# A change to a kernel

A Trainium2 kernel in raw Bass. Each change is traced through the code before it is run; then its result is given, and at the end why.

## The inputs

From the reference program:

~~~python
kernel_name = 'mk_seq_preln_d2_jaxref_r4_fa5cc8'
~~~

The reference program's inputs, by name, type and shape:

~~~text
L0_attn_hidden_states: float32 [16, 512, 256]
L0_attn_w_q: float32 [256, 256]
L0_attn_w_k: float32 [256, 256]
L0_attn_w_v: float32 [256, 256]
L0_attn_w_o: float32 [256, 256]
L0_ffn_fast_b: float32 [16, 16]
L0_ffn_w_fc: float32 [1024, 256]
L0_ffn_w_proj: float32 [256, 1024]
L0_ffn_u: float32 [1024, 16]
L0_ffn_v: float32 [16, 256]
L0_ffn_gate: float32 []
L1_attn_qkv_w: float32 [768, 256]
L1_attn_qkv_b: float32 [768]
L1_attn_out_w: float32 [256, 256]
L1_attn_out_b: float32 [256]
L1_ffn_W_in: float32 [2040, 256]
L1_ffn_b_in: float32 [2040]
L1_ffn_W_out: float32 [256, 2040]
~~~

## The kernel

This version passes the check below. Parts that the changes do not touch are left out, as marked.

~~~python
import concourse.bass as bass
from concourse import mybir
from contextlib import ExitStack
import numpy as np
F32 = mybir.dt.float32
F16 = mybir.dt.float16
ACT = mybir.ActivationFunctionType
ALU = mybir.AluOpType
AX = mybir.AxisListType
P = 128
B, S, D = 16, 512, 256
T = S // P
KD = D // P
H = 16
HD = D // H
HH = P // HD
G = 4
NG = H // G
QSCALE = HD ** -0.5
BLK = 256
F0 = 1024
M0 = F0 // P
PAR, DEPTH = 8, 7
NODES = 2 ** (DEPTH + 1) - 1
INNER = 2 ** DEPTH - 1
LEAVES = NODES - INNER
EPS = 1e-5
RANK = 16
HI, LO = 0, 1
QPART = [HI, HI, LO]
KPART = [HI, LO, HI]
SLOTS = len(QPART)
WS = 64.0
MROW = 96
NMR = 3 * (S // BLK)
KROWS = MROW + NMR
PAIR = 2
PAIRS = B // PAIR
PHASES = 8
ATT = {0: 0, 1: 1, 4: 2, 5: 3}
NATT = len(ATT)
UPD = 6
UNITS = PAIR * M0
TREES = PAIR * PAR
LEAD = {0: 5, 1: 6, 4: 5, 5: 6}
AHEAD = 15
NORM_AT = {11: 0, 12: 1, 13: 2, 15: 3}
LAST_MAX = H - 1 - LEAD[0]
T_AT, QK0_AT, V_AT, QK1_AT = LAST_MAX + 1, LAST_MAX + 2, LAST_MAX + 3, H - 1
def build(nc, t, out):
    ctx = ExitStack()
    with ctx:
        def sb(name, shape, dt=F32):
            return ctx.enter_context(nc.sbuf_tensor(name, shape, dt))
        def sem(name):
            return ctx.enter_context(nc.semaphore(name))
        x = [sb(f"x{q}", [P, T, D]) for q in range(PAIR)]
        h = sb("h", [P, T, D])
        hT = [sb(f"hT{i}", [P, 2, KD, S], F16) for i in range(PAIR)]
        wq = [sb(f"wq{l}", [P, 2, KD, D], F16) for l in range(2)]
        wk = [sb(f"wk{l}", [P, 2, KD, D], F16) for l in range(2)]
        wv = [sb(f"wv{l}", [P, 2, KD, D], F16) for l in range(2)]
        wo = [sb(f"wo{l}", [P, 2, KD, D], F16) for l in range(2)]
        wfc = sb("wfc", [P, 2, KD, F0], F16)
        wpt = sb("wpt", [P, M0, D], F16)
        sclb = sb("sclb", [P, D])
        win = sb("win", [P, 2, KD, PAR, NODES], F16)
        wout = sb("wout", [P, 2, PAR, 2, D], F16)
        bqk = sb("bqk", [P, 4])
        bv = sb("bv", [P, 1, D])
        bo = sb("bo", [P, D])
        bin_ = sb("bin_", [P, PAR, 2])
        binw = sb("binw", [P, PAR, 2])
        anc = sb("anc", [INNER, NODES], F16)
        thr = sb("thr", [P, 2])
        idf = sb("idf", [P, P])
        idb = sb("idb", [P, P], F16)
        gate = sb("gate", [P, 1])
        qst = sb("qst", [P, H, S], F16)
        kst = sb("kst", [P, H, S], F16)
        qk = sb("qk", [P, 2, S])
        parts = sb("parts", [P, 2, 4, S], F16)
        vn = sb("vn", [P, 2, T, H, 2 * HD])
        probs = sb("probs", [P, 2, T, G, S])
        oT = sb("oT", [P, NG, S])
        nmax = sb("nmax", [P, 2, T, 2, 2])
        nres = sb("nres", [P, 2, T, 2, 2])
        npart = sb("npart", [P, 2, T, 3, 2, 2], F16)
        nrow = sb("nrow", [2 * NMR, 2, S], F16)
        rden = sb("rden", [P, T, H])
        stats = sb("stats", [P, T, 6])
        mean = sb("mean", [P, T])
        dif = sb("dif", [P, T])
        vpe = sb("vpe", [P, T])
        rstd = sb("rstd", [P, T])
        mhalf = sb("mhalf", [P, T])
        zero = sb("zero", [P, T, 2, 2])
        pr = probs[:].rearrange("p a b c s -> p (a b c) s")
        rr = pr[:, 0:4, :]
        r2 = pr[:, 4:8, :]
        rhi = pr[:, 8:12, :].bitcast(F16).rearrange("p a (b s) -> p (a b) s", b=2)
        rlo = pr[:, 12:16, :].bitcast(F16).rearrange("p a (b s) -> p (a b) s", b=2)
        scaled = pr[:, 16:17, :].rearrange("p a s -> p (a s)")
        actv = pr[:, 0:4, :].rearrange("p (a b) s -> p a b s", a=2)
        masked = pr[:, 4:8, :].rearrange("p (a b) s -> p a b s", a=2)
        mhi = pr[:, 8:10, :].bitcast(F16).rearrange("p a (b s) -> p a b s", b=2)
        mlo = pr[:, 10:12, :].bitcast(F16).rearrange("p a (b s) -> p a b s", b=2)
        dec = pr[:, 12:13, :].bitcast(F16).rearrange("p o (a s) -> p (o a) s", a=2)
        def flat(lo, hi):
            return pr[:, lo:hi, :].rearrange("p a s -> p (a s)")
        wabs, tgt, tlt, scl, hlf, nhl = flat(0, 4), flat(4, 8), flat(8, 12), flat(12, 14), flat(14, 16), flat(16, 18)
        fbs, uTs, vs, g1 = flat(18, 19)[0:RANK, 0:RANK], flat(19, 21)[0:RANK], flat(21, 22)[0:RANK, 0:D], flat(22, 24)[0:RANK]
        raw_attn = flat(24, 32).rearrange("p (w k n) -> p w k n", w=8, k=KD)
        raw_fc = oT[:].rearrange("p a s -> p (a s)").rearrange("p (k n) -> p k n", k=KD)
        raw_in = qst[:].rearrange("p a s -> p (a s)").bitcast(F32)[:, 0:KD * PAR * NODES].rearrange("p (k n) -> p k n", k=KD)
        raw_out = kst[:].rearrange("p a s -> p (a s)").bitcast(F32).rearrange("p (a l e) -> p a l e", a=PAR, l=2)
        raw_pr = vn[:].rearrange("p a t h d -> p (a t h d)")[:, 0:M0 * D].rearrange("p (k n) -> p k n", k=M0)
        onesf, onesp = h[:, 0, 0:P], h[:, 1, 0:P]
        ps = ctx.enter_context(nc.psum_tensor("ps", [P, 8, S], F32))
        bank = [ps[:, i, :] for i in range(8)]
        w_in = sem("w_in")
        abs_done = sem("abs_done")
        mean_ps = sem("mean_ps")
        tern = sem("tern")
        g1_ps = sem("g1_ps")
        g1_sb = sem("g1_sb")
        low_ps = sem("low_ps")
        ones_set = sem("ones_set")
        pool_set = sem("pool_set")
        w_hi = sem("w_hi")
        w_lo = sem("w_lo")
        stack_zero = sem("stack_zero")
        krows_in = sem("krows_in")
        x_in = [sem(f"x_in{q}") for q in range(PAIR)]
        ln_stats = sem("ln_stats")
        ln_mv = sem("ln_mv")
        ln_rstd = sem("ln_rstd")
        ln_h = sem("ln_h")
        hT_ps = sem("hT_ps")
        hT_hi = sem("hT_hi")
        hT_lo = sem("hT_lo")
        xb_done = sem("xb_done")
        qk_ps = sem("qk_ps")
        v_ps = sem("v_ps")
        qk_sb = sem("qk_sb")
        qk_hi = sem("qk_hi")
        qk_lo = sem("qk_lo")
        v_sb = sem("v_sb")
        stack = [sem("stack0"), sem("stack1")]
        max_ps = sem("max_ps")
        max_rd = sem("max_rd")
        msplit = sem("msplit")
        mrow_ps = sem("mrow_ps")
        mrow_sb = sem("mrow_sb")
        mstack = [sem("mstack0"), sem("mstack1")]
        exp_ps = sem("exp_ps")
        exp_rd = sem("exp_rd")
        pv_step = sem("pv_step")
        oT_sb = sem("oT_sb")
        nat_ps = sem("nat_ps")
        rden_sb = sem("rden_sb")
        attn_sb = sem("attn_sb")
        aT_ps = sem("aT_ps")
        aT_hi = sem("aT_hi")
        aT_lo = sem("aT_lo")
        proj_ps = sem("proj_ps")
        acc_ps = sem("acc_ps")
        x_upd = sem("x_upd")
        fc_ps = sem("fc_ps")
        relu_rd = sem("relu_rd")
        sq = sem("sq")
        sq_hi = sem("sq_hi")
        sq_lo = sem("sq_lo")
        scl_mul = sem("scl_mul")
        vn_set = sem("vn_set")
        lg_ps = sem("lg_ps")
# ... lines 177 to 200 left out
        ALL_IN = 16 * (len(loads) - PAIR)
# ... lines 202 to 208 left out
        TERN = 17
        def head_at(ph, i):
            return bank[(2 if ph in (0, PHASES - 1) else 0) + i]
        def max_at(ph, e, tt):
            if ph % 2 == 0 and e < LEAD[ph]:
                return bank[tt % 2]
            return bank[(0, 1, 7)[(e % 2 * (T + 1) + tt) % 3]]
        def mrow_at(ph, p):
            if p == H // 2 - 1:
                return bank[7].bitcast(F16)
            return bank[2 + p if ph % 2 == 0 and p < 2 else 1].bitcast(F16)
        HID = [m if m < 2 else 2 + m % 2 for m in range(UNITS)]
        def tree_summed(eng, b, a, leaf):
            if a % PAR == PAR - 1 and leaf == 1:
                eng.wait_ge(acc_ps, b * (4 * T) + (3 + a // PAR) * T)
            else:
                eng.wait_ge(out_used, b * (PAIR * (2 * PAR - 1)) + (2 * a + leaf + 1 - a // PAR))
# ... lines 226 to 233 left out
            def load(b, q, wrap):
                sp.wait_ge(y_out[q], b * 16 + 16)
                sp.dma_start(x[q][:], t["x"][bass.ds(wrap * PAIR + q, 1)].rearrange("o (t p) d -> p (o t) d", p=P)).then_inc(x_in[q], 16)
            def stack_up(m):
                for hf in range(2):
                    for part in (HI, LO):
                        for c, (dst, slots) in enumerate(((qst, QPART), (kst, KPART))):
                            sp.wait_ge((qk_hi, qk_lo)[part], m * 4 + (2 * hf + c + 1))
                            for s in range(SLOTS):
                                if slots[s] == part:
                                    sp.dma_start(dst[s * HD:(s + 1) * HD, hf * HH:(hf + 1) * HH, :],
                                                 parts[:, part, 2 * hf + c, :]).then_inc(stack[hf], 16)
# ... lines 246 to 263 left out
        def _(pool):
# ... lines 265 to 268 left out
            def rstd_of(b, ph):
                pool.wait_ge(ln_mv, (b * PHASES + ph) * 7 + 7)
                nc.gpsimd.tensor_tensor(rstd[:], vpe[:], mhalf[:], ALU.pow).then_inc(ln_rstd, 1)
            def qk_low(n, c):
                pool.wait_ge(qk_sb, n * 4 + (c + 1))
                nc.gpsimd.tensor_tensor(parts[:, LO, c, :], qk[:, c % 2, :], parts[:, HI, c, :], ALU.subtract).then_inc(qk_lo, 1)
# ... lines 275 to 304 left out
            with pool.Fori(0, PAIRS) as b:
# ... lines 306 to 308 left out
                for m in range(UNITS):
                    pool.wait_ge(relu_rd, b * UNITS + (m + 1))
                    if m >= 4:
                        pool.wait_ge(sq_lo, b * UNITS + (m - 3))
                    nc.gpsimd.tensor_tensor(r2[:, m % 4, :], rr[:, m % 4, :], rr[:, m % 4, :], ALU.mult).then_inc(sq, 1)
                    if m == M0 + 3:
                        rstd_of(b, 4)
# ... lines 316 to 341 left out
        def _(act):
# ... lines 343 to 348 left out
            for i, (raw, hi, lo) in enumerate(w_parts):
                if i == len(w_parts) - 1:
                    act.wait_ge(tern, TERN)
                nc.scalar.activation(hi, raw, ACT.Copy, scale=WS).then_inc(w_hi, 1)
            def hT_high(b, ph):
                for k in range(KD):
                    act.wait_ge(hT_ps, (b * PHASES + ph) * KD + (k + 1))
                    nc.scalar.activation(hT[ph % 2][:, HI, k, :], head_at(ph, k), ACT.Copy).then_inc(hT_hi, 1)
            def qk_read(b, ph, c):
                n, l = b * NATT + ATT[ph], ph // 4
                act.wait_ge(qk_ps, n * 4 + (c + 1))
                scale = (1.0 if c % 2 else QSCALE) / WS
                bias = bqk[:, c:c + 1] if l else 0.0
                nc.scalar.activation(parts[:, HI, c, :], head_at(ph, c % 2), ACT.Identity, scale=scale, bias=bias).then_inc(qk_hi, 1)
                if c >= 2:
                    act.wait_ge(qk_lo, n * 4 + (c - 1))
                nc.scalar.activation(qk[:, c % 2, :], head_at(ph, c % 2), ACT.Identity, scale=scale, bias=bias).then_inc(qk_sb, 1)
            def values(b, ph):
                n = b * NATT + ATT[ph]
                for j in range(2):
                    act.wait_ge(v_ps, n * 2 + (j + 1))
                    nc.scalar.activation(vn[:, ph % 2, 2 * j:2 * j + 2, :, 0:HD].rearrange("p t a d -> p (t a) d"),
                                         head_at(ph, j).rearrange("p (a d) -> p a d", d=HD), ACT.Copy, scale=1.0 / WS).then_inc(v_sb, 2)
            def mrow_read(b, ph, p):
                n = b * NATT + ATT[ph]
                act.wait_ge(mrow_ps, n * (H // 2) + (p + 1))
                if p >= 2:
                    act.wait_ge(mstack[p % 2], n * (4 * 16) + 16 * (p // 2))
                nc.scalar.activation(nrow[:, p % 2, :], mrow_at(ph, p)[0:2 * NMR, 0:S], ACT.Copy).then_inc(mrow_sb, 1)
            def attention(b, ph):
                n = b * NATT + ATT[ph]
                for s in range(H + G + 1):
                    p = (s + LEAD[ph] - 1) // 2 - 1
                    if (s + LEAD[ph]) % 2 == 1 and p < H // 2:
                        mrow_read(b, ph, p)
                    if s == T_AT + 1:
                        hT_high(b, ph + 1)
                    if ph + 1 in ATT:
                        for c in {QK0_AT + 1: (0, 1), QK1_AT + 1: (2, 3)}.get(s, ()):
                            qk_read(b, ph + 1, c)
                        if s == V_AT + 1 and ph == 0:
                            values(b, ph + 1)
                        if s == AHEAD + 3:
                            mrow_read(b, ph + 1, 0)
                    if s % G == 0 and s >= 2 * G:
                        g = s // G - 2
                        act.wait_ge(pv_step, n * (4 * NG) + 4 * (g + 1))
                        nc.scalar.activation(oT[:, g, :], bank[6], ACT.Copy).then_inc(oT_sb, 1)
                    for hf in range(2):
                        if s < H:
                            g = s // G
                            if s % G == 0 and hf == 0 and g >= 2:
                                act.wait_ge(pv_step, n * (4 * NG) + 4 * (g - 1))
                            act.wait_ge(exp_ps, n * (2 * H) + (2 * s + hf + 1))
                            nc.scalar.activation(probs[:, g % 2, 2 * hf:2 * hf + 2, s % G, :],
                                                 ps[:, 2 + 2 * hf:4 + 2 * hf, :], ACT.Exp).then_inc(exp_rd, 1)
                if ph + 1 in ATT:
                    mrow_read(b, ph + 1, 1)
                for k in range(KD):
                    act.wait_ge(aT_ps, n * KD + (k + 1))
                    nc.scalar.activation(hT[ph % 2][:, HI, k, :], bank[2 + k], ACT.Copy).then_inc(aT_hi, 1)
            def send(b, q):
                act.wait_ge(y_sb, b * (PAIR * T) + (q + 1) * T)
                act.dma_start(out[bass.ds(b * PAIR + q, 1)].rearrange("o (t p) d -> p (o t) d", p=P), x[q][:]).then_inc(y_out[q], 16)
            hT_high(0, 0)
            qk_read(0, 0, 0)
            qk_read(0, 0, 1)
            values(0, 0)
            qk_read(0, 0, 2)
            qk_read(0, 0, 3)
            mrow_read(0, 0, 0)
            with act.Fori(0, PAIRS) as b:
                attention(b, 0)
                attention(b, 1)
                def square_high(m):
                    act.wait_ge(sq, b * UNITS + (m + 1))
                    nc.scalar.activation(rhi[:, m % M0, :], r2[:, m % 4, :], ACT.Copy).then_inc(sq_hi, 1)
                for m in range(UNITS):
                    act.wait_ge(fc_ps, b * UNITS + (m + 1))
                    if m >= 4:
                        act.wait_ge(sq, b * UNITS + (m - 3))
                    nc.scalar.activation(rr[:, m % 4, :], bank[HID[m]], ACT.Relu, scale=1.0 / WS).then_inc(relu_rd, 1)
                    if m >= 2:
                        square_high(m - 2)
                    if m == 3:
                        hT_high(b, 3)
                    if m == M0 + 4:
                        hT_high(b, 4)
                    if m == M0 + 5:
                        qk_read(b, 4, 0)
                        qk_read(b, 4, 1)
                square_high(UNITS - 2)
                square_high(UNITS - 1)
                qk_read(b, 4, 2)
                qk_read(b, 4, 3)
                mrow_read(b, 4, 0)
                attention(b, 4)
                attention(b, 5)
                for a in range(TREES):
                    for leaf, rows in ((1, LEAVES), (0, INNER)):
                        if leaf:
                            act.wait_ge(lg_ps, b * (2 * TREES) + (2 * a + 2))
                            if a >= 2:
                                act.wait_ge(masked_sb, b * (2 * TREES) + 2 * (a - 1))
                        else:
                            act.wait_ge(dec_sb, b * TREES + (a + 1))
                        nc.scalar.activation(actv[0:rows, a % 2, leaf, :], bank[leaf][0:rows], ACT.Silu, scale=1.0 / WS,
                                             bias=bin_[0:rows, a % PAR, leaf:leaf + 1]).then_inc(lg_act, 1)
                    if a == PAR - 1:
                        hT_high(b, 7)
                    if a == PAR + 2:
                        send(b, 0)
                    if a == TREES - 4:
                        hT_high(b + 1, 0)
                    if a == TREES - 3:
                        qk_read(b + 1, 0, 0)
                        qk_read(b + 1, 0, 1)
                    if a == TREES - 2:
                        values(b + 1, 0)
                    if a == TREES - 1:
                        qk_read(b + 1, 0, 2)
                        qk_read(b + 1, 0, 3)
                    for leaf, rows in ((0, INNER), (1, LEAVES)):
                        act.wait_ge(masked_sb, b * (2 * TREES) + (2 * a + leaf + 1))
                        if a >= 2:
                            tree_summed(act, b, a - 2, leaf)
                        nc.scalar.activation(mhi[0:rows, a % 2, leaf, :], masked[0:rows, a % 2, leaf, :], ACT.Copy).then_inc(mhi_sb, 1)
                send(b, 1)
                mrow_read(b + 1, 0, 0)
            for q in range(PAIR):
                act.wait_ge(y_out[q], 16 * PAIRS + 16)
        @block.vector
        def _(dve):
            dve.wait_ge(w_in, ALL_IN)
            nc.vector.memset(onesf, 1.0 / D).then_inc(ones_set, 1)
            nc.vector.memset(onesp, 1.0 / F0).then_inc(ones_set, 1)
            nc.vector.tensor_scalar_mul(bqk[:, 0:4:2], bqk[:, 0:4:2], QSCALE).then_inc(ones_set, 1)
            nc.vector.tensor_scalar_mul(binw[:], bin_[:], WS).then_inc(ones_set, 1)
            step = 0
            def bitlinear(w, K, N, src, seen):
                nonlocal step
                wf = w
                v3 = lambda a: a[:, 0:K * N].rearrange("p (k n) -> p k n", k=K)
                bc = lambda a: a[:, 0:N].rearrange("p (o n) -> p o n", o=1).to_broadcast([P, K, N])
                dve.wait_ge(mean_ps, seen)
                for ins in (
                    lambda: nc.vector.tensor_scalar_max(scl[:, 0:N], src, 1e-5),
                    lambda: nc.vector.tensor_scalar_mul(hlf[:, 0:N], scl[:, 0:N], 0.5),
                    lambda: nc.vector.tensor_scalar_mul(nhl[:, 0:N], scl[:, 0:N], -0.5),
# ... lines 498 to 501 left out
                    lambda: nc.vector.tensor_tensor(wf, wf, v3(tgt), ALU.add),
                    lambda: nc.vector.tensor_tensor(wf, wf, bc(scl), ALU.mult),
                ):
                    ins().then_inc(tern, 1)
# ... lines 506 to 508 left out
            K, N = M0, D
            v3 = lambda a: a[:, 0:K * N].rearrange("p (k n) -> p k n", k=K)
            bc = lambda a: a[:, 0:N].rearrange("p (o n) -> p o n", o=1).to_broadcast([P, K, N])
            dve.wait_ge(mean_ps, 3)
            nc.vector.tensor_scalar_max(sclb[:], bank[2][:, 0:D], 1e-5).then_inc(tern, 1)
            dve.wait_ge(tern, step + 1)
            nc.vector.tensor_scalar_mul(hlf[:, 0:N], sclb[:], 0.5).then_inc(tern, 1)
            nc.vector.tensor_scalar_mul(nhl[:, 0:N], sclb[:], -0.5).then_inc(tern, 1)
            dve.wait_ge(tern, step + 3)
            nc.vector.tensor_tensor(v3(tgt), raw_pr, bc(hlf), ALU.is_gt).then_inc(tern, 1)
            nc.vector.tensor_tensor(v3(tlt), raw_pr, bc(nhl), ALU.is_lt).then_inc(tern, 1)
            dve.wait_ge(tern, step + 5)
            nc.vector.tensor_tensor(wpt[:], v3(tgt), v3(tlt), ALU.subtract).then_inc(tern, 1)
            step += 6
            dve.wait_ge(tern, step)
            nc.vector.memset(vn[:], 1.0).then_inc(vn_set, 1)
            for k in range(KD):
                dve.wait_ge(low_ps, 2 * (k + 1))
                nc.vector.scalar_tensor_tensor(
                    raw_fc[:, k, :], ps[:, [0, 6][k]:[0, 6][k] + 2, :].rearrange("p a s -> p (a s)"), gate[:, 0:1],
                    raw_fc[:, k, :], ALU.mult, ALU.add).then_inc(tern, 1)
                step += 1
            assert step == TERN
            dve.wait_ge(tern, step)
            for i, (raw, hi, lo) in enumerate(w_parts):
                dve.wait_ge(w_hi, i + 1)
                nc.vector.scalar_tensor_tensor(lo, raw, WS, hi, ALU.mult, ALU.subtract).then_inc(w_lo, 1)
            dve.wait_ge(w_lo, len(w_parts))
            for st in (qst, kst):
                nc.vector.memset(st[32:64, :, :], 0.0).then_inc(stack_zero, 1)
                nc.vector.memset(st[64:MROW, :, :], 0.0).then_inc(stack_zero, 1)
            def stats_of(q, tt):
                nc.vector.bn_stats(stats[:, tt, :], x[q][:, tt, :]).then_inc(ln_stats, 1)
            def arrived(b, q):
                dve.wait_ge(x_in[q], b * 16 + 16)
                for tt in range(T):
                    stats_of(q, tt)
            def norm_step(b, ph, step):
                m = b * PHASES + ph
                even, odd = stats[:, :, 0:3], stats[:, :, 3:6]
                if step == 0:
                    dve.wait_ge(ln_stats, m * T + T)
                    nc.vector.tensor_tensor(mean[:], even[:, :, 1], odd[:, :, 1], ALU.add).then_inc(ln_mv, 1)
                    nc.vector.tensor_tensor(dif[:], even[:, :, 1], odd[:, :, 1], ALU.subtract).then_inc(ln_mv, 1)
                    nc.vector.tensor_tensor(vpe[:], even[:, :, 2], odd[:, :, 2], ALU.add).then_inc(ln_mv, 1)
                if step == 1:
                    dve.wait_ge(ln_mv, m * 7 + 3)
                    nc.vector.tensor_scalar(mean[:], mean[:], 0.5, None, ALU.mult).then_inc(ln_mv, 1)
                    nc.vector.tensor_tensor(dif[:], dif[:], dif[:], ALU.mult).then_inc(ln_mv, 1)
                    nc.vector.tensor_scalar(vpe[:], vpe[:], 1.0 / D, EPS, ALU.mult, ALU.add).then_inc(ln_mv, 1)
                if step == 2:
                    dve.wait_ge(ln_mv, m * 7 + 6)
                    nc.vector.scalar_tensor_tensor(vpe[:], dif[:], 0.25, vpe[:], ALU.mult, ALU.add).then_inc(ln_mv, 1)
                if step == 3:
                    dve.wait_ge(ln_rstd, m + 1)
                    for tt in range(T):
                        nc.vector.tensor_scalar(h[:, tt, :], x[ph % 2][:, tt, :], mean[:, tt:tt + 1], rstd[:, tt:tt + 1],
                                                ALU.subtract, ALU.mult).then_inc(ln_h, 1)
            def normalise(b, ph):
                for step in range(4):
                    norm_step(b, ph, step)
            def hT_low(b, ph):
                for k in range(KD):
                    dve.wait_ge(hT_hi, (b * PHASES + ph) * KD + (k + 1))
                    nc.vector.tensor_tensor(hT[ph % 2][:, LO, k, :], head_at(ph, k), hT[ph % 2][:, HI, k, :], ALU.subtract).then_inc(hT_lo, 1)
            def residual(b, ph, tt, ffn):
                if ffn:
                    dve.wait_ge(acc_ps, b * (4 * T) + ((ph - 2) * T + tt + 1))
                    given, scale = scaled[:, tt % 2 * D:(tt % 2 + 1) * D], 1.0
                    nc.vector.tensor_tensor(given, bank[4 + tt][:, 0:D], sclb[:], ALU.mult).then_inc(scl_mul, 1)
                    dve.wait_ge(scl_mul, b * (2 * T) + ((ph - 2) * T + tt + 1))
                else:
                    dve.wait_ge(proj_ps, (b * NATT + ATT[ph]) * 2 + (tt // 2 + 1))
                    given, scale = bank[4 + tt // 2][:, tt % 2 * D:(tt % 2 + 1) * D], 1.0 / WS
                nc.vector.scalar_tensor_tensor(x[ph % 2][:, tt, :], given, scale, x[ph % 2][:, tt, :], ALU.mult, ALU.add).then_inc(x_upd, 1)
                dve.wait_ge(x_upd, b * (UPD * T) + (ph * T + tt + 1))
                stats_of(ph % 2, tt)
            def values(b, ph):
                n = b * NATT + ATT[ph]
                for tt in range(T):
                    if tt % 2 == 0:
                        dve.wait_ge(v_ps, n * 2 + (tt // 2 + 1))
                    sv = head_at(ph, tt // 2)[:, tt % 2 * D:(tt % 2 + 1) * D].rearrange("p (a d) -> p a d", d=HD)
                    nc.vector.scalar_tensor_tensor(vn[:, ph % 2, tt, :, 0:HD], sv, 1.0 / WS, bv[:, 0, :].rearrange("p (a d) -> p a d", d=HD),
                                                   ALU.mult, ALU.add).then_inc(v_sb, 1)
            def maxima(b, ph, e):
                n, l, p = b * NATT + ATT[ph], ph // 4, e // 2
                if e % 2 == 0 and p >= 2:
                    dve.wait_ge(msplit, n * (4 * (H // 2)) + 4 * (p - 1))
                for tt in range(T):
                    dve.wait_ge(max_ps, n * (H * T) + (T * e + tt + 1))
                    if l == 0:
                        nc.vector.tensor_reduce(nmax[:, p % 2, tt, :, e % 2], max_at(ph, e, tt).rearrange("p (a s) -> p a s", s=BLK),
                                                AX.X, ALU.max, negate=True).then_inc(max_rd, 1)
                    else:
                        nc.vector.tensor_reduce(nmax[:, p % 2, tt, 0, e % 2:e % 2 + 1], max_at(ph, e, tt),
                                                AX.X, ALU.max, negate=True).then_inc(max_rd, 1)
            def attention(b, ph):
                n = b * NATT + ATT[ph]
                for e in range(LEAD[ph], H):
                    maxima(b, ph, e)
                    if e == min(NORM_AT) - 1 and ph == 0:
                        arrived(b, 1)
                    if e in NORM_AT:
                        norm_step(b, ph + 1, NORM_AT[e])
                hT_low(b, ph + 1)
                if ph + 1 in ATT:
                    if ph // 4 == 1:
                        values(b, ph + 1)
                    for e in range(LEAD[ph + 1] - 1):
                        maxima(b, ph + 1, e)
                for tt in range(T):
                    nat = bank[4 + tt % 2].rearrange("p (a c) -> p a c", c=2 * HD)
                    dve.wait_ge(nat_ps, n * T + (tt + 1))
                    nc.vector.reciprocal(rden[:, tt, :], nat[:, :, HD]).then_inc(rden_sb, 1)
                    dve.wait_ge(rden_sb, n * T + (tt + 1))
                    nc.vector.tensor_tensor(h[:, tt, :].rearrange("p (a d) -> p a d", d=HD), nat[:, :, 0:HD],
                                            rden[:, tt, :].rearrange("p (a o) -> p a o", o=1).to_broadcast([P, H, HD]),
                                            ALU.mult).then_inc(attn_sb, 1)
                for k in range(KD):
                    dve.wait_ge(aT_hi, n * KD + (k + 1))
                    nc.vector.tensor_tensor(hT[ph % 2][:, LO, k, :], bank[2 + k], hT[ph % 2][:, HI, k, :], ALU.subtract).then_inc(aT_lo, 1)
                if ph + 1 in ATT:
                    maxima(b, ph + 1, LEAD[ph + 1] - 1)
                if ph // 4 == 1:
                    dve.wait_ge(xb_done, b * PAIR + (ph % 2 + 1))
                for tt in range(T):
                    residual(b, ph, tt, False)
            def output(b, q):
                for tt in range(T):
                    dve.wait_ge(acc_ps, b * (4 * T) + ((2 + q) * T + tt + 1))
                    nc.vector.scalar_tensor_tensor(x[q][:, tt, :], bank[4 + tt][:, 0:D], 1.0 / WS, x[q][:, tt, :],
                                                   ALU.mult, ALU.add).then_inc(y_sb, 1)
            arrived(0, 0)
            normalise(0, 0)
            hT_low(0, 0)
            for e in range(LEAD[0]):
                maxima(0, 0, e)
            with dve.Fori(0, PAIRS) as b:
                attention(b, 0)
                attention(b, 1)
                def square_low(c):
                    dve.wait_ge(sq_hi, b * UNITS + (c + 1))
                    nc.vector.tensor_tensor(rlo[:, c % M0, :], r2[:, c % 4, :], rhi[:, c % M0, :], ALU.subtract).then_inc(sq_lo, 1)
                normalise(b, 3)
                for c in range(UNITS):
                    square_low(c)
                    if c == 0:
                        hT_low(b, 3)
                    if c == M0:
                        for tt in range(T):
                            residual(b, 2, tt, True)
                        normalise(b, 4)
                    if c == M0 + 2:
                        hT_low(b, 4)
                    if c == M0 + 4:
                        values(b, 4)
                maxima(b, 4, 0)
                maxima(b, 4, 1)
                for tt in range(T):
                    residual(b, 3, tt, True)
                    if tt < 3:
                        maxima(b, 4, tt + 2)
                attention(b, 4)
                attention(b, 5)
                for a in range(TREES):
                    dve.wait_ge(lg_ps, b * (2 * TREES) + (2 * a + 1))
                    if a >= 2:
                        dve.wait_ge(sel_ps, b * (2 * TREES) + 2 * (a - 1))
                    nc.vector.tensor_scalar(dec[0:INNER, a % 2, :], bank[0][0:INNER], binw[0:INNER, a % PAR, 0:1], 0.0,
                                            ALU.add, ALU.is_gt).then_inc(dec_sb, 1)
                    if a == PAR - 1:
                        hT_low(b, 7)
                    if a == TREES - 4:
                        hT_low(b + 1, 0)
                    for leaf, rows in ((0, INNER), (1, LEAVES)):
                        dve.wait_ge(sel_ps, b * (2 * TREES) + (2 * a + leaf + 1))
                        dve.wait_ge(lg_act, b * (2 * TREES) + (2 * a + 2))
                        if a >= 2:
                            dve.wait_ge(mlo_sb, b * (2 * TREES) + (2 * (a - 2) + leaf + 1))
                        nc.vector.scalar_tensor_tensor(
                            masked[0:rows, a % 2, leaf, :], bank[2 + leaf][0:rows], thr[0:rows, leaf:leaf + 1],
                            actv[0:rows, a % 2, leaf, :], ALU.is_equal, ALU.mult).then_inc(masked_sb, 1)
                    if a == 3:
                        normalise(b, 7)
                    if a == PAR + 1:
                        output(b, 0)
                    if a == TREES - 5:
                        arrived(b + 1, 0)
                        normalise(b + 1, 0)
                for e in range(2):
                    maxima(b + 1, 0, e)
                output(b, 1)
                for e in range(2, LEAD[0]):
                    maxima(b + 1, 0, e)
        @block.tensor
        def _(pe):
            mm = nc.tensor.matmul
            pe.wait_ge(w_in, ALL_IN)
            pe.wait_ge(ones_set, 4)
            pe.wait_ge(abs_done, 1)
            for j in range(2):
                for k in range(KD):
                    i = mm(bank[j], onesf, wabs[:, k * F0 + j * S:k * F0 + (j + 1) * S], start=k == 0, stop=k == KD - 1)
                i.then_inc(mean_ps, 1)
            pe.wait_ge(abs_done, 2)
            for k in range(M0):
                i = mm(bank[2][:, 0:D], onesp, wabs[:, k * D:(k + 1) * D], start=k == 0, stop=k == M0 - 1)
            i.then_inc(mean_ps, 1)
            for j in range(2):
                mm(bank[4 + j][0:RANK], fbs, uTs[:, j * S:(j + 1) * S], start=True, stop=True).then_inc(g1_ps, 1)
            pe.wait_ge(g1_sb, 1)
            pe.wait_ge(tern, 1)
            for k in range(KD):
                for j in range(2):
                    mm(bank[[0, 6][k] + j], vs[:, k * P:(k + 1) * P], g1[:, j * S:(j + 1) * S],
                       start=True, stop=True).then_inc(low_ps, 1)
            pe.wait_ge(w_lo, len(w_parts))
            pe.wait_ge(krows_in, 16)
            def product(out_ps, w, hf, width, src, before=None, moving=None):
                for k in range(KD):
                    for i, (a, c) in enumerate(((HI, HI), (LO, HI), (HI, LO))):
                        if before:
                            before(k, i)
                        if moving is None:
                            ins = mm(out_ps, w[:, a, k, hf:hf + width], src[:, c, k, :], start=k + i == 0, stop=k == KD - 1 and i == 2)
                        else:
                            ins = mm(out_ps, src[:, c, k, hf:hf + P], w[:, a, k, :], start=k + i == 0, stop=k == KD - 1 and i == 2)
                return ins
            def transposed(b, ph):
                m = b * PHASES + ph
                for tt in range(T):
                    pe.wait_ge(ln_h, m * T + (tt + 1))
                    for k in range(KD):
                        ins = nc.tensor.transpose(head_at(ph, k)[:, tt * P:(tt + 1) * P], h[:, tt, k * P:(k + 1) * P], idf[:])
                        if tt == T - 1:
                            ins.then_inc(hT_ps, 1)
            def hT_ready(b, ph):
                pe.wait_ge(hT_hi, (b * PHASES + ph) * KD + KD)
                pe.wait_ge(hT_lo, (b * PHASES + ph) * KD + KD)
            def qk_unit(b, ph, c, before=0):
                n, l = b * NATT + ATT[ph], ph // 4
                if c == 0:
                    hT_ready(b, ph)
                if c >= 2:
                    pe.wait_ge(v_sb, n * T + 2 * (c - 1))
                    if before:
                        pe.wait_ge(max_rd, n * (H * T) + before * T)
                product(head_at(ph, c % 2), (wq, wk)[c % 2][l], c // 2 * P, P, hT[ph % 2]).then_inc(qk_ps, 1)
            def v_units(b, ph):
                n, l = b * NATT + ATT[ph], ph // 4
                for tt in range(T):
                    if tt % 2 == 0:
                        pe.wait_ge(qk_sb, n * 4 + (tt // 2 + 1))
                    i = product(head_at(ph, tt // 2)[:, tt % 2 * D:(tt % 2 + 1) * D], wv[l], tt * P, P, hT[ph % 2], None, "tokens")
                    if tt % 2:
                        i.then_inc(v_ps, 1)
            def maxima(b, ph, e, tt):
                n = b * NATT + ATT[ph]
                v = T * e + tt
                if v == 0 and ph % 2:
                    pe.wait_ge(v_sb, n * T + T)
                    pe.wait_ge(mrow_sb, n * (H // 2))
                if v == 0 and ph == 4:
                    pe.wait_ge(v_sb, n * T + T)
                if v == {0: 0, 4: T}.get(ph, T * (QK1_AT - AHEAD + 1)):
                    pe.wait_ge(qk_sb, n * 4 + 4)
                if e % HH == 0 and tt == 0:
                    pe.wait_ge(stack[e // HH], n * (16 * 2 * SLOTS) + 16 * 2 * SLOTS)
                if ph % 2 == 0 and e < LEAD[ph]:
                    last = v - 1
                elif e % 2 == 0:
                    last = v - 2
                else:
                    last = v - 1 if tt < 2 else v - 2
                    if tt == 2 and e >= 3 and (ph % 2 or e > LEAD[ph]):
                        pe.wait_ge(mrow_sb, n * (H // 2) + (e - 1) // 2)
                if last > 0:
                    pe.wait_ge(max_rd, n * (H * T) + last)
                mm(max_at(ph, e, tt), qst[0:MROW, e, tt * P:(tt + 1) * P], kst[0:MROW, e, :],
                   start=True, stop=True).then_inc(max_ps, 1)
# ... lines 790 to 802 left out
            def scores(b, ph, s, hf):
                n = b * NATT + ATT[ph]
                v = 2 * s + hf
                if v == 0 and ph % 2 == 0:
                    pe.wait_ge(mrow_sb, n * (H // 2) + 2)
                if v >= 2:
                    pe.wait_ge(exp_rd, n * (2 * H) + (v - 1))
                elif hf == 1 and ph > 0:
                    pe.wait_ge(x_upd, b * (UPD * T) + ph * T)
                for kt in (2 * hf, 2 * hf + 1):
                    i = mm(bank[2 + kt], kst[0:KROWS, s, kt * P:(kt + 1) * P], qst[0:KROWS, s, :], start=True, stop=True)
                i.then_inc(exp_ps, 1)
            def hidden(b, m):
                ph = 2 + m // M0
                if m % M0 == 0:
                    hT_ready(b, ph)
                if m >= 4:
                    pe.wait_ge(relu_rd, b * UNITS + (m - 1))
                product(bank[HID[m]], wfc, m % M0 * P, P, hT[ph % 2]).then_inc(fc_ps, 1)
            def logits(b, a, leaf):
                ph = 6 + a // PAR
                rows = (INNER, LEAVES)[leaf]
                if a % PAR == 0 and leaf == 0:
                    hT_ready(b, ph)
                if a >= 1:
                    pe.wait_ge(lg_act, b * (2 * TREES) + 2 * a)
                product(bank[leaf][0:rows], win[:, :, :, a % PAR, :], leaf * INNER, rows, hT[ph % 2]).then_inc(lg_ps, 1)
            def attention(b, ph):
                n, l, nxt = b * NATT + ATT[ph], ph // 4, ph + 1
                if ph == 4:
                    pe.wait_ge(x_upd, b * (UPD * T) + ph * T)
                if ph % 2 == 0:
                    maxima_row(b, ph, 1)
# ... lines 836 to 877 left out
                def natural(tt):
                    if tt >= 2:
                        pe.wait_ge(attn_sb, n * T + (tt - 1))
                    for g in range(NG):
                        i = nc.tensor.transpose(bank[4 + tt % 2][:, g * P:(g + 1) * P], oT[:, g, tt * P:(tt + 1) * P], idf[:])
                    i.then_inc(nat_ps, 1)
                def aT_arrives(k, i):
                    if i == 0:
                        pe.wait_ge(aT_hi, n * KD + (k + 1))
                    if i == 2:
                        pe.wait_ge(aT_lo, n * KD + (k + 1))
                def projected(half):
                    for tt in (2 * half, 2 * half + 1):
                        i = product(bank[4 + half][:, tt % 2 * D:(tt % 2 + 1) * D], wo[l], tt * P, P, hT[ph % 2],
                                    None if tt else aT_arrives, "tokens")
                    i.then_inc(proj_ps, 1)
# ... lines 894 to 903 left out
                    pe.wait_ge(attn_sb, n * T + (tt + 1))
                    for k in range(KD):
                        i = nc.tensor.transpose(bank[2 + k][:, tt * P:(tt + 1) * P], h[:, tt, k * P:(k + 1) * P], idf[:])
                        if tt == T - 1:
                            i.then_inc(aT_ps, 1)
                if nxt == 2:
                    hidden(b, 1)
                if nxt == 6:
                    logits(b, 0, 1)
                if nxt in ATT:
                    maxima(b, nxt, LEAD[nxt] - 1, 0)
                    maxima(b, nxt, LEAD[nxt] - 1, 1)
                projected(0)
                if nxt in ATT:
                    maxima(b, nxt, LEAD[nxt] - 1, 2)
                    maxima(b, nxt, LEAD[nxt] - 1, 3)
                projected(1)
            def project(b, m, tt):
                c = m % M0
                for part in (rhi, rlo):
                    i = mm(bank[4 + tt][:, 0:D], part[:, c, tt * P:(tt + 1) * P], wpt[:, c, :],
                           start=c == 0 and part is rhi, stop=c == M0 - 1 and part is rlo)
                if c == M0 - 1:
                    i.then_inc(acc_ps, 1)
            def leave(a, leaf, tt):
                c, rows = a % PAR, (INNER, LEAVES)[leaf]
                for i, (part, w) in enumerate(((mhi, HI), (mhi, LO), (mlo, HI))):
                    ins = mm(bank[4 + tt][:, 0:D], part[0:rows, a % 2, leaf, tt * P:(tt + 1) * P], wout[0:rows, w, c, leaf, :],
                             start=c == 0 and leaf == 0 and i == 0, stop=c == PAR - 1 and leaf == 1 and i == 2)
                return ins
            def tree_sum(b, a):
                if a == 0:
                    pe.wait_ge(x_upd, b * (UPD * T) + UPD * T)
                if a == PAR:
                    pe.wait_ge(y_sb, b * (PAIR * T) + T)
                for leaf in range(2):
                    pe.wait_ge(mlo_sb, b * (2 * TREES) + (2 * a + leaf + 1))
                    for tt in range(T):
                        i = leave(a, leaf, tt)
                        if a % PAR == PAR - 1 and leaf == 1:
                            i.then_inc(acc_ps, 1)
                    if not (a % PAR == PAR - 1 and leaf == 1):
                        i.then_inc(out_used, 1)
            transposed(0, 0)
            qk_unit(0, 0, 0)
            qk_unit(0, 0, 1)
            v_units(0, 0)
            qk_unit(0, 0, 2)
            qk_unit(0, 0, 3)
            for e in range(LEAD[0]):
                for tt in range(T):
                    maxima(0, 0, e, tt)
            maxima_row(0, 0, 0)
            with pe.Fori(0, PAIRS) as b:
                attention(b, 0)
                attention(b, 1)
                for m in range(2, UNITS + 1):
                    if m < UNITS:
                        hidden(b, m)
                    if m >= M0 + 7:
                        maxima(b, 4, m - M0 - 7, 0)
                        maxima(b, 4, m - M0 - 7, 1)
                    if m >= 3:
                        c = m - 3
                        pe.wait_ge(sq_lo, b * UNITS + (c + 1))
                        if c % M0 == 0:
                            pe.wait_ge(x_upd, b * (UPD * T) + (2 + c // M0) * T)
                        for tt in range(T):
                            project(b, c, tt)
                        if m >= M0 + 7:
                            maxima(b, 4, m - M0 - 7, 2)
                            maxima(b, 4, m - M0 - 7, 3)
                    if m == 3:
                        pe.wait_ge(relu_rd, b * UNITS + 2)
                        transposed(b, 3)
                    if m == M0 + 4:
                        transposed(b, 4)
                    if m == M0 + 5:
                        qk_unit(b, 4, 0)
                        qk_unit(b, 4, 1)
                    if m == M0 + 6:
                        v_units(b, 4)
                    if m == M0 + 7:
                        qk_unit(b, 4, 2, 1)
                        qk_unit(b, 4, 3, 1)
                pe.wait_ge(sq_lo, b * UNITS + UNITS)
                for tt in range(T):
                    for m in (UNITS - 2, UNITS - 1):
                        project(b, m, tt)
                    if tt < 3:
                        for j in range(T):
                            maxima(b, 4, tt + 2, j)
                    if tt == 0:
                        maxima_row(b, 4, 0)
                attention(b, 4)
                attention(b, 5)
                for a in range(TREES + 1):
                    if 0 < a < TREES:
                        logits(b, a, 0)
                        logits(b, a, 1)
                    if a == PAR - 1 or TREES - 4 <= a < TREES:
                        pe.wait_ge(masked_sb, b * (2 * TREES) + 2 * a)
                    if a == PAR - 1:
                        transposed(b, 7)
                    if a == TREES - 4:
                        transposed(b + 1, 0)
                    if a == TREES - 3:
                        qk_unit(b + 1, 0, 0)
                        qk_unit(b + 1, 0, 1)
                    if a == TREES - 2:
                        v_units(b + 1, 0)
                    if a == TREES - 1:
                        qk_unit(b + 1, 0, 2)
                        qk_unit(b + 1, 0, 3)
                    if a >= 2:
                        tree_sum(b, a - 2)
                    if a == PAR - 1:
                        hT_ready(b, 7)
                    if a == TREES - 4:
                        hT_ready(b + 1, 0)
                    if a == TREES - 3:
                        pe.wait_ge(qk_sb, (b + 1) * (NATT * 4) + 2)
                    if a == TREES - 2:
                        pe.wait_ge(v_sb, (b + 1) * (NATT * T) + T)
                    if a == TREES - 1:
                        pe.wait_ge(qk_sb, (b + 1) * (NATT * 4) + 4)
                    if a < TREES:
                        pe.wait_ge(dec_sb, b * TREES + (a + 1))
                        for leaf, rows in ((0, INNER), (1, LEAVES)):
                            if a >= 1:
                                pe.wait_ge(masked_sb, b * (2 * TREES) + (2 * (a - 1) + leaf + 1))
                            mm(bank[2 + leaf][0:rows], anc[:, leaf * INNER:leaf * INNER + rows], dec[0:INNER, a % 2, :],
                               start=True, stop=True).then_inc(sel_ps, 1)
                pe.wait_ge(lg_act, b * (2 * TREES) + 2 * TREES)
# ... lines 1038 to 1047 left out
def bits(c):
    return c.astype(np.float16).view(np.uint16)
# ... lines 1050 to 1069 left out
def by_feature(w):
    return w.reshape(-1, H // HH, HH, HD).transpose(0, 1, 3, 2).reshape(-1, D)
def kernel(**inp):
# ... lines 1073 to 1097 left out
    for name, v in data.items():
        arrays[f"in_{name}"] = np.ascontiguousarray(v)
        t[name] = nc.dram_tensor(f"in_{name}", v.shape, mybir.dt.from_np(v.dtype), kind="ExternalInput").ap()
    out = nc.dram_tensor("out_0", (B, S, D), F32, kind="ExternalOutput").ap()
# ... lines 1102 to 1105 left out
~~~

## The check

Each version is built for the chip and then run in the instruction-level simulator with its race detector on. The run must end, and the outputs must be finite and agree with the reference within bounds. A version can fail by a data race, a semaphore race, a deadlock, NaN or inf, wrong values, a read of memory that it has not written, or a refusal by the build. The simulator fills memory that was never written with NaN and refuses most reads of bytes that still belong to an earlier tile.

## Change 1, to the kernel above

~~~diff
--- before.py
+++ after.py
@@ -100,7 +100,7 @@
         r2 = pr[:, 4:8, :]
         rhi = pr[:, 8:12, :].bitcast(F16).rearrange("p a (b s) -> p (a b) s", b=2)
         rlo = pr[:, 12:16, :].bitcast(F16).rearrange("p a (b s) -> p (a b) s", b=2)
-        scaled = pr[:, 16:17, :].rearrange("p a s -> p (a s)")
+        scaled = pr[:, 16:18, :].rearrange("p a (c d) -> p (a c) d", c=2)
         actv = pr[:, 0:4, :].rearrange("p (a b) s -> p a b s", a=2)
         masked = pr[:, 4:8, :].rearrange("p (a b) s -> p a b s", a=2)
         mhi = pr[:, 8:10, :].bitcast(F16).rearrange("p a (b s) -> p a b s", b=2)
@@ -424,12 +424,12 @@
                     act.wait_ge(sq, b * UNITS + (m + 1))
                     nc.scalar.activation(rhi[:, m % M0, :], r2[:, m % 4, :], ACT.Copy).then_inc(sq_hi, 1)
                 for m in range(UNITS):
+                    if m >= 2:
+                        square_high(m - 2)
                     act.wait_ge(fc_ps, b * UNITS + (m + 1))
                     if m >= 4:
                         act.wait_ge(sq, b * UNITS + (m - 3))
                     nc.scalar.activation(rr[:, m % 4, :], bank[HID[m]], ACT.Relu, scale=1.0 / WS).then_inc(relu_rd, 1)
-                    if m >= 2:
-                        square_high(m - 2)
                     if m == 3:
                         hT_high(b, 3)
                     if m == M0 + 4:
@@ -573,9 +573,7 @@
                     nc.vector.tensor_tensor(hT[ph % 2][:, LO, k, :], head_at(ph, k), hT[ph % 2][:, HI, k, :], ALU.subtract).then_inc(hT_lo, 1)
             def residual(b, ph, tt, ffn):
                 if ffn:
-                    dve.wait_ge(acc_ps, b * (4 * T) + ((ph - 2) * T + tt + 1))
-                    given, scale = scaled[:, tt % 2 * D:(tt % 2 + 1) * D], 1.0
-                    nc.vector.tensor_tensor(given, bank[4 + tt][:, 0:D], sclb[:], ALU.mult).then_inc(scl_mul, 1)
+                    given, scale = scaled[:, tt, :], 1.0
                     dve.wait_ge(scl_mul, b * (2 * T) + ((ph - 2) * T + tt + 1))
                 else:
                     dve.wait_ge(proj_ps, (b * NATT + ATT[ph]) * 2 + (tt // 2 + 1))
@@ -651,11 +649,16 @@
                     dve.wait_ge(sq_hi, b * UNITS + (c + 1))
                     nc.vector.tensor_tensor(rlo[:, c % M0, :], r2[:, c % 4, :], rhi[:, c % M0, :], ALU.subtract).then_inc(sq_lo, 1)
                 normalise(b, 3)
+                def scale_out(ph, tts):
+                    for tt in tts:
+                        dve.wait_ge(acc_ps, b * (4 * T) + ((ph - 2) * T + tt + 1))
+                        nc.vector.tensor_tensor(scaled[:, tt, :], bank[4 + tt][:, 0:D], sclb[:], ALU.mult).then_inc(scl_mul, 1)
                 for c in range(UNITS):
                     square_low(c)
                     if c == 0:
                         hT_low(b, 3)
                     if c == M0:
+                        scale_out(2, range(T))
                         for tt in range(T):
                             residual(b, 2, tt, True)
                         normalise(b, 4)
@@ -666,6 +669,7 @@
                 maxima(b, 4, 0)
                 maxima(b, 4, 1)
                 for tt in range(T):
+                    scale_out(3, (tt,))
                     residual(b, 3, tt, True)
                     if tt < 3:
                         maxima(b, 4, tt + 2)
@@ -966,9 +970,11 @@
                     if m >= 3:
                         c = m - 3
                         pe.wait_ge(sq_lo, b * UNITS + (c + 1))
-                        if c % M0 == 0:
-                            pe.wait_ge(x_upd, b * (UPD * T) + (2 + c // M0) * T)
+                        if c == 0:
+                            pe.wait_ge(x_upd, b * (UPD * T) + 2 * T)
                         for tt in range(T):
+                            if c == M0:
+                                pe.wait_ge(scl_mul, b * (2 * T) + (tt + 1))
                             project(b, c, tt)
                         if m >= M0 + 7:
                             maxima(b, 4, m - M0 - 7, 2)
~~~

### Trace

1. The hunks in order.
 - `scaled` grows from `pr[:, 16:17, :]` (flat, 512 columns) to `pr[:, 16:18, :]`, viewed as [P, 4, 256] F32.
 - ACT's unit loop issues `square_high(m - 2)` before the relu of unit m. This touches `sq`, `sq_hi`, `rhi`, `rr`, `relu_rd`.
 - `residual` with `ffn` loses its `acc_ps` wait and its multiply. It reads `scaled[:, tt, :]` after the `scl_mul` wait.
 - `scale_out` is added on DVE: it waits on `acc_ps`, reads `bank[4 + tt]`, writes `scaled[:, tt, :]` and increments `scl_mul`.
 - `scale_out(2, range(T))` goes before the phase 2 residuals, and `scale_out(3, (tt,))` before each phase 3 residual.
 - PE at c == 8 no longer waits for `x_upd`. It waits for `scl_mul` at tt+1 before each `project`.

2. Shape of `scaled`. `"p a (c d) -> p (a c) d", c=2` turns [P, 2, 512] into [P, 4, 256], with strides 512 and 256 that merge into one step of 256. Indices tt = 0..3 are in bounds. The multiply has one PSUM input, `bank[4 + tt][:, 0:D]`, and one SBUF input, `sclb`, with an SBUF output. The Trainium skill on PSUM allows VectorE one PSUM tensor input, so the operands are legal.

3. Who else owns slot 17? `rr`, `r2`, `rhi` and `rlo` end at 16, and the tree views end at 13. `nhl` at `flat(16, 18)` is setup scratch, read by DVE before `TERN`.
 - Probs parity 1 holds slots 16..31. Before phase 2, group 3 of attention 1 is its last user. ACT waits for `pv_step` 16 before its last `oT` copy, and DVE waits for every `nat_ps` before going on, so those reads are over.
 - After phase 3, the exp of s = 4 and s = 5 writes slots 16 and 17. PE enters `attention(b, 4)` with `pe.wait_ge(x_upd, b * (UPD * T) + ph * T)`, which is 24b+16, meaning all four phase 3 residuals are complete. Exp waits on `exp_ps`, which comes from later matmuls. The larger view closes on that wait.

4. Counts of `scl_mul`. Each b adds four in phase 2 and four in phase 3, so 8 = 2*T. Residual (2, 0) waits for 8b+1, (2, 3) for 8b+4, (3, 0) for 8b+5, (3, 3) for 8b+8. Each increment is issued earlier on DVE. All increments come from VectorE, whose queue is strict FIFO, so count tt+1 means multiply tt. Read-after-write on `scaled` still has its explicit semaphore wait.
 Write-after-read: `scaled[:, tt, :]` is rewritten in phase 3, after `residual(b, 2, tt, True)` waited for its own `x_upd`. Ordered.

5. Does PE overwrite a bank still being read at c == 8? `project(b, 8, tt)` starts a new group with `start=c == 0 and part is rhi` (c is 0 inside). It now waits for 8b+tt+1, which multiply tt posts on completing its read of `bank[4 + tt]`. The residual reads only `scaled` and `x`. While PE writes bank 4, DVE may still read banks 5..7. These are different banks, and the PSUM page's collision concerns the same bank and quadrant. No conflict.

6. Did the removed `x_upd` wait of 24b+12 protect anything else? The next PE uses of normalised data are `transposed(b, 4)` at m = 12, gated by `ln_h`, and that follows the residuals on DVE. Its banks 0 and 1 were last read by `hT_high(b, 3)` and `hT_low(b, 3)`, and `hT_ready` at `hidden(b, 8)` covers both.
 `h` is rewritten by `normalise(b, 4)`. `scale_out(2, ...)` waits for acc_ps 16b+4 first, and that is posted after `transposed(b, 3)` on PE. Nothing lost its cover.

7. Counts of `acc_ps`. Per b there are 4 + 4 + 8 = 16 = 4*T. `scale_out` waits at 16b+1..4 for phase 2 and 16b+5..8 for phase 3, as the removed line did. `output` still waits above those.

8. Can the earlier `square_high` overwrite `rhi` while PE reads it? `square_high(8)` writes slot 0, last read by `project(b, 0, ...)`. ACT is now past relu 9, thus past fc_ps 10, posted by `hidden(b, 9)`. PE issued that after `project` of c = 5. MATMULs complete in program order by the PSUM page, so c = 0 is done. For `square_high(15)`, unchanged after the loop, slot 7 is likewise free. For `rlo`, `square_low(8)` follows `sq_hi` 9 and inherits the same order. At the start, `square_high(0)` follows the ACT waits on all of attention 1's `pv_step`, so slots 8..15 have no probs readers left.

9. Other WAR edges: `rr[:, m % 4]` still waits for sq m-3. Pool's write of `r2[:, m % 4]` still waits for `sq_lo` m-3, which follows the matching `sq_hi`. Both remain.

10. Does the new order create a cycle? Relu m now needs Pool square m-2, which needs relu m-2 and, from unit 4, `sq_lo` m-5.
 - m = 2: square 0 needs relu 0 only.
 - m = 3: square 1 needs relu 1. Then fc_ps 4, then `hT_high(b, 3)`. PE reaches `transposed(b, 3)` after `project` 0, which needs sq_lo 1. DVE issues `square_low(0)` before it blocks in `hT_low(b, 3)`. It advances.
 - m = 6: square 4 needs sq_lo 1, given.

11. The middle, where DVE stalls at c = 8. `square_low(8)` needs sq_hi 9, issued at ACT iteration 10 before relu 10; Pool square 8 needs relu 8 and sq_lo 5. `scale_out(2, ...)` needs `project` 7 at PE m = 10, which needs sq_lo 8. DVE has posted that.
 `normalise(b, 4)` needs `rstd_of(b, 4)` after Pool square 11. That needs relu 11 and sq_lo 8. ACT iteration 11 needs square 9 (sq_lo 6) and fc_ps 12, and `hidden(b, 11)` precedes `project` 8 on PE. The multiplies are ahead of `normalise`, so PE's new wait is also met. No cycle.

12. The late trips. DVE's `hT_low(b, 4)` at c = 10 needs ACT iteration 12 and PE m = 12, where `project` 9 needs sq_lo 10, already posted. `values(b, 4)` at c = 12 needs PE m = 14, with sq_lo 12, and `qk_read` 0 and 1 at ACT iteration 13.
 At m = 15, PE's `maxima(b, 4, 0, 2)` waits for a max_rd that DVE gives only after its c loop. That needs sq_hi 16, thus relu 15, thus `hidden(b, 15)`, already issued before that wait; Pool square 15 needs sq_lo 12. It runs through.

13. Phase 3 tail: PE projects units 14 and 15 for tt and then issues maxima; DVE does `scale_out(3, (tt,))`, residual, then `maxima(b, 4, tt + 2)`. This is the same DVE sequence of waits and reads as the removed lines gave, so it matches PE's order.

14. Parts of attention, `maxima_row` and the Pool program are left out; no changed line depends on an unseen one. The riskiest access is `project` 8 starting a new sum in `bank[4 + tt]` before the phase 2 residuals end. The line `pe.wait_ge(scl_mul, b * (2 * T) + (tt + 1))` closes it. The arithmetic is the same and no fault was found, so the forecast is a pass.

Verdict before the run: it passes the check (chance of passing: 93 in 100).

### Result

The version passed the check. It also gave the right result on a Trainium2 chip.

## Why change 1 passed

A near version deadlocked:

~~~text
DeadlockException: Deadlock detected!
simulate(): machine quiescent with 13 timeline(s) still parked — deadlock:
  Core 0: DVE waits for PE, PE waits for DVE.
  The program has branches, so an instruction said to be still to come may never run.
  Core 0: DVE is stuck at I-4068 (TensorTensor, kernel.py:655): acc_ps (Sem149) is 5 and must be >= 6. PE I-6934 (Matmult, kernel.py:928) adds 1 on each pass of its loop, and PE is stuck in that loop at I-7191; 15 more instructions would add to it.
  Core 0: PE is stuck at I-7191 (Matmult, kernel.py:792): max_rd (Sem132) is 136 and must be >= 137. DVE I-3170 (TensorReduce, kernel.py:599) adds 1 on each pass of its loop, and DVE i
~~~

From that version to this one:

~~~diff
--- before.py
+++ after.py
@@ -650,6 +650,6 @@
                     nc.vector.tensor_tensor(rlo[:, c % M0, :], r2[:, c % 4, :], rhi[:, c % M0, :], ALU.subtract).then_inc(sq_lo, 1)
                 normalise(b, 3)
-                def scale_out(ph):
-                    for tt in range(T):
+                def scale_out(ph, tts):
+                    for tt in tts:
                         dve.wait_ge(acc_ps, b * (4 * T) + ((ph - 2) * T + tt + 1))
                         nc.vector.tensor_tensor(scaled[:, tt, :], bank[4 + tt][:, 0:D], sclb[:], ALU.mult).then_inc(scl_mul, 1)
@@ -659,5 +659,5 @@
                         hT_low(b, 3)
                     if c == M0:
-                        scale_out(2)
+                        scale_out(2, range(T))
                         for tt in range(T):
                             residual(b, 2, tt, True)
@@ -669,6 +669,6 @@
                 maxima(b, 4, 0)
                 maxima(b, 4, 1)
-                scale_out(3)
-                for tt in range(T):
+                for tt in range(T):
+                    scale_out(3, (tt,))
                     residual(b, 3, tt, True)
                     if tt < 3:
~~~

The easiest break was the phase 3 tail, where PE and DVE alternate. For each `tt`, PE projects units 14 and 15 into `bank[4 + tt]`, posts `acc_ps`, then, for `tt < 3`, issues `maxima(b, 4, tt + 2, j)`. Each of those maxima waits for `max_rd` with `last = v - 1`, so PE moves on only as DVE reads them. `scale_out(3, (tt,))` keeps DVE in step: one `acc_ps` wait, one residual, then `maxima(b, 4, tt + 2)`.

The near version called `scale_out(3)` before the loop, waiting for all four sums first. Its message shows b = 0: `acc_ps` is 5 (4 from phase 2 plus `tt` = 0) and 6 is needed. PE needs `max_rd` 137, with n*H*T = 2*64 = 128, so last = 9 and v = 10: e = 2, tt = 2. The count 136 is e = 0 and e = 1 read. DVE reads e = 2 only after residual 0, behind the wait for 6; PE posts 6 only after those maxima. The rule comes from the code's waits and the message.

At c = 8 the `scl_mul` wait for `tt + 1` similarly holds `project` off `bank[4 + tt]` until its multiply has read it.

The trace in hindsight. The forecast was right. Step 13 decided the place that the near version got wrong, though it compared the new order with the removed lines and counted no `max_rd`. Steps 4, 5, 6, 10 and 11 close the new `scl_mul` handover and the earlier `square_high`; their counts (8 per b, 16b+4, sq_lo m-5) recount correctly. Step 14 overstates in saying that no changed line depends on an unseen one. Step 3 and the opening case of step 8 rest partly on `pv_step` increments that are left out. The pass settles, for the simulator, the doubts about a cycle and about slot 17; the right result on the chip comes from its own run.

To carry over. When a wait and its read are hoisted out of a per-tile loop on one engine, check whether the other engine's later posts depend on reads that the first engine makes inside that loop, and keep the interleaving if they do.
